# Token tower: graph embedding, tanh recurrence, mixture of experts, attention, routed FFN

A Trainium2 kernel in raw Bass, and a series of changes to it. Each change is traced through the code, then its result is given.

The kernel handles 64 sequences of 128 tokens as `NG` = 16 groups of four, with one program per engine inside a `Block`. In the first loop, `body`, four stages with lags 0 to 3 work on different groups in the same trip; the second loop, `tail`, does attention and the final routed feed-forward with lags 0 and 1, and `run` unrolls the first and last trips around a `Fori`. The running result of every group stays in `H`, matmul outputs pass through eight PSUM banks, and the sync engine loads the inputs and stores each finished group. Counting semaphores order the engines against one another; `hold` is a `wait_ge` that adds a `nop` when its count depends on a loop variable.

## The inputs

The reference program's inputs, by name, type and shape:

~~~text
x: int32 [64, 128]
L0_tok_emb_table: float32 [129, 64]
L0_tok_W_in: float32 [64, 64]
L0_tok_b_oah: float32 [64]
L0_attn_W_ih: float32 [64, 64]
L0_attn_W_hh: float32 [64, 64]
L0_attn_b_ih: float32 [64]
L0_attn_b_hh: float32 [64]
L0_ffn_gate_w: float32 [64, 8]
L0_ffn_gate_b: float32 [8]
L0_ffn_W1: float32 [8, 64, 128]
L0_ffn_b1: float32 [8, 128]
L0_ffn_W2: float32 [8, 128, 64]
L0_ffn_b2: float32 [8, 64]
L1_ffn_router_w: float32 [32, 64]
L1_ffn_router_b: float32 [32]
L1_ffn_W1: float32 [32, 64, 16]
L1_ffn_b1: float32 [32, 16]
L1_ffn_W2: float32 [32, 16, 64]
L1_ffn_b2: float32 [32, 64]
~~~

## The kernel

This version passes the check below. Parts that the changes do not touch are left out, as marked.

~~~python
import concourse.bass as bass
from concourse import mybir
from contextlib import ExitStack
def lm_tower_kernel(nc, tok, tok_cols, weights, diag_b2, emb_last, out, COLS):
    fp32, bf16, fp16, i32 = (mybir.dt.float32, mybir.dt.bfloat16, mybir.dt.float16, mybir.dt.int32)
    ALU = mybir.AluOpType
    ACT = mybir.ActivationFunctionType
    AX = mybir.AxisListType
    P = 128
    B, T = tok.shape
    D = 64
    HALF = P // 2
    VROWS = T + 1
    GS = 4
    NG = B // GS
    GT = GS * T
    GD = GS * D
    E1, H1 = 8, 128
    E2, H2 = 32, 16
    CH = E2 * H2 // P
    WS = 256.0
    BIG = 2.0 ** 100
    EPS_LN = 1e-5
    EPS_NORM_SQ = 1e-24
    LAG_N, LAG_R, LAG_M = 1, 2, 3
    ctx = ExitStack()
    with ctx:
        def sb(name, shape, dt):
            return ctx.enter_context(nc.sbuf_tensor(name, shape, dt))
        def bank(name):
            return ctx.enter_context(nc.psum_tensor(name, [P, 512], fp32))
        def sem(name):
            return ctx.enter_context(nc.semaphore(name))
        W = sb("W", [P, COLS["_total"]], fp32)
        def w(name):
            a, n = COLS[name]
            return W[:, a:a + n]
# ... lines 38 to 77 left out
        pos_dram = nc.dram_tensor("pos_scratch", [B, T], bf16, kind="Internal").ap()
        H = sb("H", [P, NG * GD], fp32)
        XS = sb("XS", [P, NG * GT], fp16)
        CW = sb("CW", [P, NG * GS * E1], fp32)
# ... lines 82 to 112 left out
        LN = ("rnn", "moe", "att", "ffn")
# ... lines 114 to 119 left out
        expS = sb("expS", [P, GS, T], fp32)
        rden = sb("rden", [P, GS], fp32)
        ctxn = sb("ctxn", [P, GS, D], fp32)
        x4 = sb("x4", [P, GS, D], fp32)
        x4_parts = sb("x4_parts", [P, GS, 2, D], fp16)
        xs4 = sb("xs4", [P, GT], fp16)
        rlog = sb("rlog", [P, GS, E2], fp32)
        req = sb("req", [P, GS, E2], fp32)
        rmax = sb("rmax", [P, 2, GS], fp32)
        route = sb("route", [P, GS, 3, E2], bf16)
        routeT = sb("routeT", [3 * E2, GT], bf16)
        f1 = sb("f1", [P, CH, GT], fp32)
        ps_xp = bank("ps_xp")
        ps_t = bank("ps_t")
        ps_r = bank("ps_r")
        ps_up = [bank(f"ps_up{i}") for i in range(2)]
        ps_dn = [bank(f"ps_dn{i}") for i in range(2)]
        ps_x = bank("ps_x")
        ps_th = ps_t[:, 0:256].bitcast(fp16)
        ps_rh = ps_r[:, 0:256].bitcast(fp16)
        ps_rb = ps_r[:, 0:256].bitcast(bf16)
        w_ld, tok_ld, pos_st, grp_ld, out_st = (sem(n) for n in ("w_ld", "tok_ld", "pos_st", "grp_ld", "out_st"))
        consts, ids, prep, prep_a, pos_steps = (sem(n) for n in ("consts", "ids", "prep", "prep_a", "pos_steps"))
        onehot_rdy, graph_rdy, pe_mm, peT_rdy, sq_rdy, ss_rdy, pool_t, win_rdy = (sem(n) for n in (
            "onehot_rdy", "graph_rdy", "pe_mm", "peT_rdy", "sq_rdy", "ss_rdy", "pool_t", "win_rdy"))
        hn_mm, hn_rdy, gath_mm, gath_steps, h1_rdy = (sem(n) for n in (
            "hn_mm", "hn_rdy", "gath_mm", "gath_steps", "h1_rdy"))
        x1_rdy, x1T_mm, x1T_rdy, xp_mm, step_mm, state_rdy, back_mm = (sem(n) for n in (
            "x1_rdy", "x1T_mm", "x1T_rdy", "xp_mm", "step_mm", "state_rdy", "back_mm"))
        ln_bn = {k: sem(f"ln_bn_{k}") for k in LN}
        ln_mv = {k: sem(f"ln_mv_{k}") for k in LN}
        ln_ve = {k: sem(f"ln_ve_{k}") for k in LN}
        ln_rs = {k: sem(f"ln_rs_{k}") for k in LN}
        h2_rdy, x2_rdy, hi2_rdy, x2p_rdy, xsT_mm, xs_rdy, logit_mm, logit_rdy = (sem(n) for n in (
            "h2_rdy", "x2_rdy", "hi2_rdy", "x2p_rdy", "xsT_mm", "xs_rdy", "logit_mm", "logit_rdy"))
        ldiff_rdy, lexp_rdy, top_steps, cw_rdy, cwT_mm, cwT_rdy, b2_mm, h2b_rdy = (sem(n) for n in (
            "ldiff_rdy", "lexp_rdy", "top_steps", "cw_rdy", "cwT_mm", "cwT_rdy", "b2_mm", "h2b_rdy"))
        up_mm, gelu_rdy, dn_mm, prod_rdy, sum_a, sum_b = (sem(n) for n in (
            "up_mm", "gelu_rdy", "dn_mm", "prod_rdy", "sum_a", "sum_b"))
        x3_rdy, x3T_mm, x3T_rdy, s_mm, exp_rdy, ctx_mm, den_rdy, ctx_rdy, h4_rdy = (sem(n) for n in (
            "x3_rdy", "x3T_mm", "x3T_rdy", "s_mm", "exp_rdy", "ctx_mm", "den_rdy", "ctx_rdy", "h4_rdy"))
        x4_rdy, hi4_rdy, x4p_rdy, xs4T_mm, xs4_rdy, rlog_mm, rt_steps, route_rdy = (sem(n) for n in (
            "x4_rdy", "hi4_rdy", "x4p_rdy", "xs4T_mm", "xs4_rdy", "rlog_mm", "rt_steps", "route_rdy"))
        routeT_mm, routeT_rdy, f1_mm, f1_act, f1_dve, f2_mm, fin_rdy = (sem(n) for n in (
            "routeT_mm", "routeT_rdy", "f1_mm", "f1_act", "f1_dve", "f2_mm", "fin_rdy"))
        TOP_STEPS = 11
        RT_STEPS = 5
        def Hg(g):
            return H[:, bass.ts(g, GD)]
        def Hg3(g):
            return Hg(g).rearrange("p (s d) -> p s d", s=GS)
        def over_d(ap):
            return ap.unsqueeze(2).broadcast_to([ap.shape[0], GS, D])
        def over_e(ap, e):
            return ap.unsqueeze(2).broadcast_to([P, GS, e])
        def over_s(ap, rows, n):
            return ap.unsqueeze(1).broadcast_to([rows, GS, n])
        def wait_pos(eng, s, v):
            if not isinstance(v, int) or v > 0:
                eng.wait_ge(s, v)
        def hold(eng, s, v):
            eng.wait_ge(s, v)
            if not isinstance(v, int):
                eng.nop(nofuse=True)
        def run(program, lags):
            eng, body = program
            top = max(lags)
            def on(i):
                return [i - lag if 0 <= i - lag < NG else None for lag in lags]
            for i in range(top + 1):
                body(*on(i))
            with eng.Fori(top + 1, NG) as i:
                body(*[i - lag if lag else i for lag in lags])
            for i in range(NG, NG + top):
                body(*on(i))
        block = ctx.enter_context(nc.Block())
        @block.sync
        def _(sp):
            sp.dma_start(tok_i[:, :], tok).then_inc(tok_ld, 16)
            sp.dma_start(tok_ci[:, :], tok_cols).then_inc(tok_ld, 16)
            sp.dma_start(W[:, :], weights).then_inc(w_ld, 16)
            sp.dma_start(emb129[:, :], emb_last).then_inc(w_ld, 16)
            sp.dma_start(b2diag[:, :], diag_b2).then_inc(w_ld, 16)
            sp.wait_ge(pos_steps, 8)
            sp.dma_start(pos_dram, pos_h[:, :]).then_inc(pos_st, 16)
            sp.wait_ge(pos_st, 16)
            tok_flat = tok.rearrange("b t -> (b t)")
            pos_flat = pos_dram.rearrange("b t -> (b t)")
            def load_group(g):
                sp.dma_start(tok_b[:, bass.ts(g, GT)], tok_flat[bass.ts(g, GT)].partition_broadcast(P)).then_inc(grp_ld, 16)
                sp.dma_start(pos_b[:, bass.ts(g, GT)], pos_flat[bass.ts(g, GT)].partition_broadcast(P)).then_inc(grp_ld, 16)
            load_group(0)
            with sp.Fori(1, NG) as g:
                sp.wait_ge(grp_ld, g * 32)
                load_group(g)
            out_v = out.rearrange("b t d -> t b d")
            with sp.Fori(0, NG) as g:
                sp.wait_ge(fin_rdy, g + 1)
                sp.dma_start(out_v[:, bass.ts(g, GS), :], Hg3(g)).then_inc(out_st, 16)
            sp.wait_ge(out_st, 16 * NG)
        @block.gpsimd
        def _(pool):
            pool.memset(ident[:, :], 0.0)
            pool.memset(own[:, :], 0.0)
            pool.memset(later[:, :], 1.0)
            pool.memset(e_base[:, :], 2.718281828459045)
            pool.memset(neg_half[:, :], -0.5)
            pool.memset(whh_bd[:, :], 0.0)
            pool.memset(state[:, :, :], 0.0)
            pool.memset(hn[:, :, :], 1.0)
            pool.memset(x3[:, :, :], 1.0)
# ... lines 231 to 237 left out
                               pattern=[[-1, P]], channel_multiplier=1)
            pool.affine_select(out=later[:, :], in_=later[:, :], compare_op=ALU.is_ge, fill=0.0, base=0,
                               pattern=[[-1, T]], channel_multiplier=1).then_inc(ids, 1)
            for k in range(3):
                pool.wait_ge(ids, k + 1)
                o = own[k * E2:(k + 1) * E2, :].rearrange("p (e h) -> p e h", h=H2)
                pool.affine_select(out=o, in_=o, compare_op=ALU.not_equal, fill=1.0, base=0,
                                   pattern=[[-1, E2], [0, H2]], channel_multiplier=1).then_inc(ids, 1)
            pool.wait_ge(ids, 4)
            pool.tensor_copy(ident_h[:, :], ident[:, :])
            pool.tensor_copy(ident_b[:, :], ident[:, :]).then_inc(ids, 1)
            def rstd_of(k, g):
                hold(pool, ln_mv[k], g + 1)
                pool.tensor_scalar(ve[k][:, :], mv[k][:, :, 1], EPS_LN, None, ALU.add).then_inc(ln_ve[k], 1)
                pool.wait_ge(ln_ve[k], g + 1)
                pool.tensor_tensor(rstd[k][:, :], ve[k][:, :], neg_half[:, :], ALU.pow).then_inc(ln_rs[k], 1)
            def body(t, n, r, m):
                if r is not None:
                    rstd_of("moe", r)
                if t is not None:
                    pool.wait_ge(peT_rdy, t + 1)
                    pool.tensor_tensor(pe_sq[:, :], peT[:, :], peT[:, :], ALU.mult).then_inc(sq_rdy, 1)
                    hold(pool, ss_rdy, t + 1)
                    pool.tensor_scalar(pe_sc[:, :], pe_ss[:, :], EPS_NORM_SQ, None, ALU.max).then_inc(pool_t, 1)
                    pool.wait_ge(pool_t, t * 2 + 1)
                    pool.tensor_tensor(pe_rn[:, :], pe_sc[:, :], neg_half[0:D, :], ALU.pow).then_inc(pool_t, 1)
                    pool.wait_ge(pool_t, t * 2 + 2)
                    pool.wait_ge(hn_mm, t)
                    pool.tensor_tensor(w_in_n[:, :, :], over_s(w("w_in")[0:D, :], D, D), over_d(pe_rn[:, :]),
                                       ALU.mult).then_inc(win_rdy, 1)
                if r is not None:
                    pool.wait_ge(ldiff_rdy, r + 1)
                    pool.tensor_tensor(lexp[:, :, :].rearrange("p s e -> p (s e)"), e_base[:, :],
                                       ldiff[:, :, :].rearrange("p s e -> p (s e)"), ALU.pow).then_inc(lexp_rdy, 1)
                def sums(p):
                    k = p % 2
                    if p:
                        pool.wait_ge(sum_b, m * 4 + p)
                    else:
                        pool.wait_ge(h2b_rdy, m + 1)
                    hold(pool, prod_rdy, m * 4 + (p + 1))
                    pool.tensor_tensor(Hg3(m), Hg3(m), prod[:, k, :, 0, :], ALU.add).then_inc(sum_a, 1)
                    hold(pool, sum_a, m * 4 + (p + 1))
                    pool.tensor_tensor(Hg3(m), Hg3(m), prod[:, k, :, 1, :], ALU.add).then_inc(sum_b, 1)
                if m is not None:
                    sums(0)
                    sums(1)
                if t is not None:
                    rstd_of("rnn", t)
                if m is not None:
                    sums(2)
                    sums(3)
            run((pool, body), (0, LAG_N, LAG_R, LAG_M))
            def tail(a, f):
                if a is not None:
                    rstd_of("att", a)
                if f is not None:
                    rstd_of("ffn", f)
            run((pool, tail), (0, 1))
        @block.scalar
        def _(act):
            def body(t, n, r, m):
                def gelu(e):
                    act.wait_ge(up_mm, m * 8 + (e + 1))
                    if not isinstance(m, int) or m * 8 + e - 3 > 0:
                        act.wait_ge(dn_mm, m * 8 + (e - 3))
                    act.activation(hT[:, e % 4, :], ps_up[e % 2][:, :], ACT.Gelu, bias=w("b1")[:, e:e + 1],
                                   scale=1.0 / WS).then_inc(gelu_rdy, 1)
                def tanh(k):
                    act.wait_ge(step_mm, n * 4 + (k + 1))
                    if k == 0:
                        wait_pos(act, back_mm, n)
                    act.activation(state[:, k, :], ps_xp[:, k * HALF:(k + 1) * HALF], ACT.Tanh,
                                   bias=rnn_bias[:, :]).then_inc(state_rdy, 1)
                if n is not None:
                    act.wait_ge(x1T_mm, n + 1)
                    wait_pos(act, xp_mm, n)
                    act.activation(x1T[:, :], ps_t[0:D, :], ACT.Copy).then_inc(x1T_rdy, 1)
                if m is not None:
                    gelu(0)
                    gelu(1)
                if n is not None:
                    tanh(0)
                if t is not None:
                    act.wait_ge(pe_mm, t + 1)
                    act.activation(peT[:, :], ps_t[0:D, :], ACT.Copy).then_inc(peT_rdy, 1)
                if r is not None:
                    act.wait_ge(xsT_mm, r + 1)
                    act.activation(XS[:, bass.ts(r, GT)], ps_rh, ACT.Copy).then_inc(xs_rdy, 1)
                if n is not None:
                    tanh(1)
                if m is not None:
                    gelu(2)
                if n is not None:
                    tanh(2)
                if m is not None:
                    gelu(3)
                if t is not None:
                    act.wait_ge(hn_mm, t + 1)
                    wait_pos(act, gath_mm, t)
                    act.activation(hn[:, :, 0:D], ps_t[:, 0:GD].rearrange("p (s d) -> p s d", s=GS),
                                   ACT.Copy).then_inc(hn_rdy, 1)
                if n is not None:
                    tanh(3)
                if m is not None:
                    gelu(4)
                    gelu(5)
                if r is not None:
                    act.wait_ge(cwT_mm, r + 1)
                    act.activation(cwT[:, :], ps_r[0:GS * E1, 0:P], ACT.Copy).then_inc(cwT_rdy, 1)
                if m is not None:
                    gelu(6)
                    gelu(7)
            act.wait_ge(prep, 1)
            run((act, body), (0, LAG_N, LAG_R, LAG_M))
            def tail(a, f):
                def relu(c):
                    act.wait_ge(f1_mm, f * 4 + (c + 1))
                    wait_pos(act, f2_mm, f)
                    act.activation(f1[:, c, :], ps_up[c % 2][:, :] if c < 2 else ps_dn[c % 2][:, :], ACT.Relu,
                                   scale=1.0 / WS).then_inc(f1_act, 1)
                if a is not None:
                    act.wait_ge(x3T_mm, a + 1)
                    act.activation(x3T[:, :], ps_t[0:D, :], ACT.Copy).then_inc(x3T_rdy, 1)
                if f is not None:
                    act.wait_ge(xs4T_mm, f + 1)
                    wait_pos(act, f1_mm, f * 4)
                    act.activation(xs4[:, :], ps_rh, ACT.Copy).then_inc(xs4_rdy, 1)
                if a is not None:
                    act.wait_ge(s_mm, a + 1)
                    wait_pos(act, ctx_mm, a)
                    act.activation(expS[:, :, :].rearrange("p s t -> p (s t)"), ps_t[:, :], ACT.Exp,
                                   scale=float(D) ** -0.5).then_inc(exp_rdy, 1)
                if f is not None:
                    act.wait_ge(routeT_mm, f + 1)
                    act.activation(routeT[:, :], ps_rb[0:3 * E2, :], ACT.Copy).then_inc(routeT_rdy, 1)
                    relu(0)
                    relu(2)
            run((act, tail), (0, 1))
        @block.tensor
        def _(pe):
            pe.wait_ge(ids, 5)
            pe.wait_ge(w_ld, 48)
            pe.wait_ge(prep, 1)
            def body(t, n, r, m):
                def up(e):
                    if not isinstance(m, int) or m * 8 + e - 1 > 0:
                        pe.wait_ge(gelu_rdy, m * 8 + (e - 1))
                    if e == 0:
                        pe.wait_ge(xs_rdy, m + 1)
                    xs = XS[:, bass.ts(m, GT)]
                    pe.matmul(ps_up[e % 2][:, :], w1_hi[:, e * H1:(e + 1) * H1], xs, start=True, stop=False)
                    pe.matmul(ps_up[e % 2][:, :], w1_lo[:, e * H1:(e + 1) * H1], xs, start=False,
                              stop=True).then_inc(up_mm, 1)
                def down(e):
                    pe.wait_ge(gelu_rdy, m * 8 + (e + 1))
                    p = e // 2
                    if e % 2 == 0 and (not isinstance(m, int) or m * 4 + p - 1 > 0):
                        pe.wait_ge(prod_rdy, m * 4 + (p - 1))
                    for s in range(GS):
                        c = s * 2 * D + (e % 2) * D
                        last = pe.matmul(ps_dn[p % 2][:, c:c + D], hT[:, e % 4, s * T:(s + 1) * T],
                                         w("w2")[:, e * D:(e + 1) * D], start=True, stop=True)
                    last.then_inc(dn_mm, 1)
                def step(k):
                    if k:
                        pe.wait_ge(state_rdy, n * 4 + k)
                    prev = (k - 1) % GS
                    pe.matmul(ps_xp[:, k * HALF:(k + 1) * HALF], whh_bd[:, :], state[:, prev, :], start=False,
                              stop=True, skip_group_check=True).then_inc(step_mm, 1)
                if n is not None:
                    hold(pe, x1_rdy, n + 1)
                    for s in range(GS):
                        last = pe.transpose(ps_t[0:D, s * T:(s + 1) * T], x1[:, s, :], ident[:, :])
                    last.then_inc(x1T_mm, 1)
                if m is not None:
                    up(0)
                    up(1)
                if n is not None:
                    pe.wait_ge(x1T_rdy, n + 1)
                    if not isinstance(n, int) or n > 0:
                        hold(pe, state_rdy, n * 4)
                    xin = x1T[:, :].rearrange("p (s c t) -> p c s t", s=GS, c=2)
                    for c in range(2):
                        last = pe.matmul(ps_xp[c * HALF:(c + 1) * HALF, 0:GS * HALF], w("w_ih")[0:D, :], xin[:, c],
                                         start=True, stop=False, skip_group_check=True)
                    last.then_inc(xp_mm, 1)
                    step(0)
                if t is not None:
                    pe.wait_ge(onehot_rdy, t + 1)
                    if n is not None:
                        pe.wait_ge(x1T_rdy, n + 1)
                    pe.matmul(ps_t[0:D, :], w("emb"), onehot[:, :], start=True, stop=False)
                    pe.matmul(ps_t[0:D, :], emb129[:, :], onehot129[:, :], start=False, stop=True).then_inc(pe_mm, 1)
# ... lines 432 to 444 left out
                if r is not None:
                    pe.wait_ge(xs_rdy, r + 1)
                    for s in range(GS):
                        x = XS[:, bass.ds(r * GT + s * T, T)]
                        pe.matmul(ps_r[:, s * E1:(s + 1) * E1], x, gate_hi[:, :], start=True, stop=False)
                        last = pe.matmul(ps_r[:, s * E1:(s + 1) * E1], x, gate_lo[:, :], start=False, stop=True)
# ... lines 451 to 478 left out
                    pe.transpose(ps_r[0:GS * E1, 0:P], cw_now[:, :],
                                 ident[:, :]).then_inc(cwT_mm, 1)
                if m is not None:
                    up(6)
                    down(5)
                if r is not None:
                    pe.wait_ge(cwT_rdy, r + 1)
                    pe.matmul(ps_r[:, 0:GD], cwT[:, :], b2diag[:, :], start=True, stop=True).then_inc(b2_mm, 1)
                if m is not None:
                    up(7)
                    down(6)
                if n is not None:
                    if r is not None:
                        pe.wait_ge(h2b_rdy, r + 1)
                    hold(pe, state_rdy, n * 4 + 4)
                    for k in range(GS):
                        for c in range(2):
                            h = slice(c * HALF, (c + 1) * HALF)
                            last = pe.matmul(ps_r[h, k * D:(k + 1) * D], state[h, k, :], ident[h, h],
                                             start=True, stop=True)
                    last.then_inc(back_mm, 1)
                if m is not None:
                    down(7)
            run((pe, body), (0, LAG_N, LAG_R, LAG_M))
            def tail(a, f):
                if a is not None:
                    wait_pos(pe, ctx_rdy, a)
                    hold(pe, x3_rdy, a + 1)
                    for s in range(GS):
                        last = pe.transpose(ps_t[0:D, s * T:(s + 1) * T], x3[:, s, 0:D], ident[:, :])
                    last.then_inc(x3T_mm, 1)
                if f is not None:
                    pe.wait_ge(x4p_rdy, f + 1)
                    for s in range(GS):
                        last = pe.transpose(ps_rh[:, s * T:(s + 1) * T],
                                            x4_parts[:, s, :, :].rearrange("p a d -> p (a d)"), ident_h[:, :])
                    last.then_inc(xs4T_mm, 1)
                if a is not None:
                    pe.wait_ge(x3T_rdy, a + 1)
                    for s in range(GS):
# ... lines 519 to 534 left out
                if f is not None:
# ... lines 536 to 541 left out
                    for c in range(CH):
# ... lines 543 to 551 left out
                        pe.matmul(dst, f1_lo[:, cols], xs4[:, :], start=False, stop=True).then_inc(f1_mm, 1)
                    wait_pos(pe, fin_rdy, f)
                    for s in range(GS):
                        pe.matmul(ps_x[:, s * D:(s + 1) * D], routeT[:, s * T:(s + 1) * T], f2_bias[:, :],
                                  start=(s == 0), stop=False, skip_group_check=True)
                    for c in range(CH):
# ... lines 558 to 561 left out
                        for s in range(GS):
                            last = pe.matmul(ps_x[:, s * D:(s + 1) * D], f1[:, c, s * T:(s + 1) * T],
                                             w("f2")[:, c * D:(c + 1) * D], start=False, stop=(c == CH - 1),
                                             skip_group_check=True)
# ... lines 566 to 568 left out
        def _(dve):
            steps = {"pos": 0, "prep": 0}
            def link(ins, s, key):
                steps[key] += 1
                ins.then_inc(s, 1)
                dve.wait_ge(s, steps[key])
            dve.wait_ge(tok_ld, 32)
            dve.wait_ge(consts, 1)
            link(dve.tensor_scalar(mask_r[:, :], tok_i[:, :], 0.0, None, ALU.not_equal), pos_steps, "pos")
            link(dve.reduce_sum(length[:, :], mask_r[:, :], AX.X), pos_steps, "pos")
            link(dve.tensor_scalar(pos_a[:, :], t_row[:, :], -1.0, length[:, :], ALU.mult, ALU.add), pos_steps, "pos")
            link(dve.tensor_scalar(pos_n[:, :], pos_a[:, :], 0.0, float(VROWS), ALU.is_lt, ALU.mult), pos_steps, "pos")
            link(dve.tensor_tensor(pos_w[:, :], pos_a[:, :], pos_n[:, :], ALU.add), pos_steps, "pos")
            link(dve.tensor_scalar(tok_z[:, :], tok_ci[:, :], 0.0, 0.5, ALU.is_equal, ALU.mult), pos_steps, "pos")
            link(dve.tensor_tensor(tok_c[:, :], tok_ci[:, :], tok_z[:, :], ALU.add), pos_steps, "pos")
            link(dve.tensor_tensor(pos_h[:, :], pos_w[:, :], mask_r[:, :], ALU.mult), pos_steps, "pos")
            dve.wait_ge(w_ld, 48)
            dve.wait_ge(ids, 5)
            for h in range(2):
                q = slice(h * HALF, (h + 1) * HALF)
                dve.tensor_copy(whh_bd[q, q], w("w_hh")[q, :])
            def halves(hi, lo, name):
                link(dve.tensor_scalar(w(name), w(name), WS, None, ALU.mult), prep_a, "prep")
                link(dve.tensor_copy(hi[:, :], w(name)), prep_a, "prep")
                link(dve.tensor_tensor(lo[:, :], w(name), hi[:, :], ALU.subtract), prep_a, "prep")
            halves(w1_hi, w1_lo, "w1")
            halves(gate_hi, gate_lo, "gate")
            halves(rout_hi, rout_lo, "rout")
            halves(f1_hi, f1_lo, "f1")
            q = [slice(k * E2, (k + 1) * E2) for k in range(3)]
            link(dve.scalar_tensor_tensor(out=part[:, :], in0=w("f1b")[0:3 * E2, :], scalar=WS, in1=own[:, :],
                                          op0=ALU.mult, op1=ALU.mult), prep_a, "prep")
            link(dve.tensor_scalar(own[0:E2, :], own[0:E2, :], -1.0, BIG, ALU.add, ALU.mult), prep_a, "prep")
            link(dve.tensor_copy(f1_pick[:, :], part[:, :]), prep_a, "prep")
            link(dve.tensor_tensor(part2[:, :], part[:, :], f1_pick[:, :], ALU.subtract), prep_a, "prep")
# ... lines 604 to 606 left out
            link(dve.tensor_copy(f1_pick[q[2], :], part[q[2], :]), prep_a, "prep")
            link(dve.tensor_tensor(f1_pick[q[0], :], f1_pick[q[0], :], own[q[0], :], ALU.add), prep_a, "prep")
            fb = w("f2b")[0:3 * E2, :]
            link(dve.tensor_copy(f2_bias[:, :], fb), prep_a, "prep")
# ... lines 611 to 614 left out
            link(dve.tensor_copy(f2_bias[q[2], :], bpart[q[2], :]), prep_a, "prep")
            dve.tensor_tensor(rnn_bias[:, :], w("b_ih"), w("b_hh"), ALU.add).then_inc(prep, 1)
            def stats_of(k, g, after=None):
                if after is not None:
                    hold(dve, after, g + 1)
                for s in range(GS):
                    last = dve.bn_stats(bn[k][:, s, :], Hg(g)[:, s * D:(s + 1) * D])
                last.then_inc(ln_bn[k], 1)
                hold(dve, ln_bn[k], g + 1)
                for s in range(GS):
                    last = dve.bn_aggr(mv[k][:, s, :], bn[k][:, s, :])
                last.then_inc(ln_mv[k], 1)
            def normalise(k, g, dst):
                dve.wait_ge(ln_rs[k], g + 1)
                for s in range(GS):
                    last = dve.tensor_scalar(dst[:, s, 0:D], Hg(g)[:, s * D:(s + 1) * D], mv[k][:, s, 0:1],
                                             rstd[k][:, s:s + 1], ALU.subtract, ALU.mult)
                return last
            def split(x, parts, g, hi_sem, x_sem):
                dve.wait_ge(x_sem, g + 1)
                dve.tensor_copy(parts[:, :, 0, :], x[:, :, :]).then_inc(hi_sem, 1)
                dve.wait_ge(hi_sem, g + 1)
                return dve.tensor_tensor(parts[:, :, 1, :], x[:, :, :], parts[:, :, 0, :], ALU.subtract)
            def body(t, n, r, m):
                def weigh(p):
                    dve.wait_ge(dn_mm, m * 8 + (2 * p + 2))
                    if not isinstance(m, int) or m * 4 + p - 1 > 0:
                        dve.wait_ge(sum_b, m * 4 + (p - 1))
                    cw = CW[:, bass.ts(m, GS * E1)].rearrange("p (s e) -> p s e", s=GS)[:, :, 2 * p:2 * p + 2]
                    dve.tensor_tensor(prod[:, p % 2, :, :, :],
                                      ps_dn[p % 2][:, :].rearrange("p (s k d) -> p s k d", s=GS, k=2),
                                      cw.unsqueeze(3).broadcast_to([P, GS, 2, D]), ALU.mult).then_inc(prod_rdy, 1)
                if r is not None:
                    dve.wait_ge(back_mm, r + 1)
                    dve.tensor_tensor(Hg(r), ps_r[:, 0:GD], Hg(r), ALU.add).then_inc(h2_rdy, 1)
                    stats_of("moe", r, h2_rdy)
                if t is not None:
                    dve.wait_ge(grp_ld, t * 32 + 32)
                    wait_pos(dve, pe_mm, t)
                    pos = pos_b[:, bass.ts(t, GT)]
# ... lines 655 to 663 left out
                if t is not None:
                    dve.wait_ge(sq_rdy, t + 1)
                    dve.tensor_reduce(pe_ss[:, :], pe_sq[:, :].rearrange("p (s t) -> p s t", s=GS), AX.X,
                                      ALU.add).then_inc(ss_rdy, 1)
                    wait_pos(dve, gath_mm, t)
                    for s in range(GS):
# ... lines 670 to 679 left out
                if t is not None:
                    sums = ps_t[:, 0:GS * (D + 1)].rearrange("p (s d) -> p s d", s=GS)
                    dve.wait_ge(gath_mm, t + 1)
                    dve.tensor_scalar(deg[:, :], sums[:, :, D], 1.0, None, ALU.max).then_inc(gath_steps, 1)
                    dve.wait_ge(gath_steps, t * 3 + 1)
                    dve.reciprocal(rdeg[:, :], deg[:, :]).then_inc(gath_steps, 1)
                    dve.wait_ge(gath_steps, t * 3 + 2)
                    dve.tensor_tensor(gath[:, :, :], sums[:, :, 0:D], over_d(rdeg[:, :]), ALU.mult).then_inc(gath_steps, 1)
                    dve.wait_ge(gath_steps, t * 3 + 3)
                    dve.tensor_tensor(Hg3(t), gath[:, :, :], over_s(w("b_oah"), P, D), ALU.add).then_inc(h1_rdy, 1)
                    stats_of("rnn", t, h1_rdy)
                if r is not None:
                    dve.wait_ge(b2_mm, r + 1)
                    dve.tensor_tensor(Hg(r), ps_r[:, 0:GD], Hg(r), ALU.add).then_inc(h2b_rdy, 1)
                if t is not None:
                    wait_pos(dve, x1T_mm, t)
                    normalise("rnn", t, x1).then_inc(x1_rdy, 1)
                if m is not None:
                    weigh(3)
            def route_top2(r):
                k = [0]
                def step(ins):
                    k[0] += 1
                    ins.then_inc(top_steps, 1)
                    dve.wait_ge(top_steps, r * TOP_STEPS + k[0])
                dve.wait_ge(logit_mm, r + 1)
                dve.scalar_tensor_tensor(out=logit[:, :, :], in0=ps_r[:, 0:GS * E1].rearrange("p (s e) -> p s e", s=GS),
                                         scalar=1.0 / WS, in1=over_s(w("gate_b"), P, E1), op0=ALU.mult,
                                         op1=ALU.add).then_inc(logit_rdy, 1)
                dve.wait_ge(logit_rdy, r + 1)
                step(dve.tensor_reduce(lmax[:, 0, :], logit[:, :, :], AX.X, ALU.max))
# ... lines 711 to 735 left out
            def tail(a, f):
                if a is not None:
                    if isinstance(a, int) and a == 0:
                        dve.wait_ge(sum_b, 4 * NG)
                    stats_of("att", a)
                if f is not None:
                    stats_of("ffn", f, h4_rdy)
                if a is not None:
                    wait_pos(dve, ctx_mm, a)
                    normalise("att", a, x3).then_inc(x3_rdy, 1)
                if f is not None:
                    normalise("ffn", f, x4).then_inc(x4_rdy, 1)
                    split(x4, x4_parts, f, hi4_rdy, x4_rdy).then_inc(x4p_rdy, 1)
                    dve.wait_ge(rlog_mm, f + 1)
                    dve.scalar_tensor_tensor(out=rlog[:, :, :], in0=ps_r[:, 0:GS * E2].rearrange("p (s e) -> p s e", s=GS),
                                             scalar=1.0 / WS, in1=over_s(w("rout_b"), P, E2), op0=ALU.mult,
                                             op1=ALU.add).then_inc(rt_steps, 1)
                    dve.wait_ge(rt_steps, f * RT_STEPS + 1)
                    dve.tensor_reduce(rmax[:, 0, :], rlog[:, :, :], AX.X, ALU.max).then_inc(rt_steps, 1)
                    dve.wait_ge(rt_steps, f * RT_STEPS + 2)
                    dve.tensor_tensor(req[:, :, :], rlog[:, :, :], over_e(rmax[:, 0, :], E2),
                                      ALU.is_equal).then_inc(rt_steps, 1)
                    dve.wait_ge(rt_steps, f * RT_STEPS + 3)
                    dve.tensor_tensor(rlog[:, :, :], req[:, :, :], rank32[:, :, :], ALU.mult).then_inc(rt_steps, 1)
                    dve.wait_ge(rt_steps, f * RT_STEPS + 4)
                    dve.tensor_reduce(rmax[:, 1, :], rlog[:, :, :], AX.X, ALU.max).then_inc(rt_steps, 1)
                    dve.wait_ge(rt_steps, f * RT_STEPS + 5)
                    wait_pos(dve, routeT_mm, f)
                    for k in range(3):
                        last = dve.tensor_tensor(route[:, :, k, :], rlog[:, :, :], over_e(rmax[:, 1, :], E2), ALU.is_equal)
                    last.then_inc(route_rdy, 1)
                if a is not None:
                    sums = ps_t[:, 0:GS * (D + 1)].rearrange("p (s d) -> p s d", s=GS)
                    dve.wait_ge(ctx_mm, a + 1)
                    dve.reciprocal(rden[:, :], sums[:, :, D]).then_inc(den_rdy, 1)
                    dve.wait_ge(den_rdy, a + 1)
                    dve.tensor_tensor(ctxn[:, :, :], sums[:, :, 0:D], over_d(rden[:, :]), ALU.mult).then_inc(ctx_rdy, 1)
                    dve.wait_ge(ctx_rdy, a + 1)
                    dve.tensor_tensor(Hg3(a), ctxn[:, :, :], Hg3(a), ALU.add).then_inc(h4_rdy, 1)
                if f is not None:
                    for c in (1, 3):
                        dve.wait_ge(f1_mm, f * 4 + (c + 1))
                        dve.tensor_scalar(f1[:, c, :], (ps_up[1] if c < 2 else ps_dn[1])[:, :], 1.0 / WS, 0.0, ALU.mult,
                                          ALU.max).then_inc(f1_dve, 1)
                    dve.wait_ge(f2_mm, f + 1)
                    dve.scalar_tensor_tensor(out=Hg3(f), in0=ps_x[:, 0:GD].rearrange("p (s d) -> p s d", s=GS),
                                             scalar=0.0, in1=Hg3(f), op0=ALU.max, op1=ALU.add).then_inc(fin_rdy, 1)
            run((dve, tail), (0, 1))
def kernel(**inputs):
    import numpy as _np
    import concourse.bacc as _bacc
    from concourse import mybir as _mybir
    from concourse.bass_utils import run_bass_kernel_spmd as _run
    x = {k: _np.ascontiguousarray(v) for k, v in inputs.items()}
    P = 128
    up, down = x["L0_ffn_W1"], x["L0_ffn_W2"]
    f_up, f_down = x["L1_ffn_W1"], x["L1_ffn_W2"]
    def twice(a):
        return _np.concatenate([a, a], 0)
    def every(a):
        return _np.tile(a.reshape(1, -1), (P, 1))
    def four(a):
        return _np.tile(a, (4, 1))
    pieces = {
        "emb": x["L0_tok_emb_table"][:P],
        "w_in": twice(x["L0_tok_W_in"].T),
        "w_ih": twice(x["L0_attn_W_ih"].T),
        "w_hh": twice(x["L0_attn_W_hh"].T),
        "b_ih": twice(x["L0_attn_b_ih"].reshape(-1, 1)),
        "b_hh": twice(x["L0_attn_b_hh"].reshape(-1, 1)),
        "b_oah": every(x["L0_tok_b_oah"]),
        "w1": twice(up.transpose(1, 0, 2).reshape(64, -1)),
        "b1": x["L0_ffn_b1"].T,
        "w2": down.transpose(1, 0, 2).reshape(P, -1),
        "gate": twice(x["L0_ffn_gate_w"]),
        "gate_b": every(x["L0_ffn_gate_b"]),
        "rout": twice(x["L1_ffn_router_w"].T),
        "rout_b": every(x["L1_ffn_router_b"]),
        "f1": twice(f_up.transpose(1, 0, 2).reshape(64, -1)),
        "f1b": every(x["L1_ffn_b1"]),
        "f2": f_down.reshape(4, P, 64).transpose(1, 0, 2).reshape(P, -1),
        "f2b": four(x["L1_ffn_b2"]),
    }
    cols, at = {}, 0
    for name, piece in pieces.items():
        cols[name] = (at, piece.shape[1])
        at += piece.shape[1]
    cols["_total"] = at
    weights = _np.ascontiguousarray(_np.concatenate(list(pieces.values()), 1))
    b2 = x["L0_ffn_b2"]
    b2_diag = _np.zeros((32, 256), b2.dtype)
    for s in range(4):
        b2_diag[8 * s:8 * s + 8, 64 * s:64 * s + 64] = b2
    arrays = {
        "tok": x["x"],
        "tok_cols": _np.ascontiguousarray(x["x"].T),
        "weights": weights,
        "diag_b2": b2_diag,
        "emb_last": _np.ascontiguousarray(x["L0_tok_emb_table"][P:]),
    }
    nc = _bacc.Bacc("TRN2", target_bir_lowering=False, num_devices=1)
    args = [nc.dram_tensor(n, a.shape, _mybir.dt.from_np(a.dtype), kind="ExternalInput").ap() for n, a in arrays.items()]
    out = nc.dram_tensor("out", (64, 128, 64), _mybir.dt.float32, kind="ExternalOutput").ap()
    lm_tower_kernel(nc, *args, out, cols)
    r = _run(nc, [arrays], core_ids=[0])
    return r.results[0]["out"]
~~~

## The check

Each version is built for the chip and then run in the instruction-level simulator with its race detector on. The run must end, and the outputs must be finite and agree with the reference within bounds. A version can fail by a data race (a PSUM bank conflict among them), a semaphore race, a deadlock, NaN or inf, wrong values, a read of memory that it has not written, or a refusal by the build. The simulator fills memory that was never written with NaN and refuses most reads of bytes that still belong to an earlier tile.

## Change 1, to the kernel above

~~~diff
--- before.py
+++ after.py
@@ -129,6 +129,7 @@
         route = sb("route", [P, GS, 3, E2], bf16)
         routeT = sb("routeT", [3 * E2, GT], bf16)
         f1 = sb("f1", [P, CH, GT], fp32)
+        fin = sb("fin", [P, 2, GS, D], fp32)
         ps_xp = bank("ps_xp")
         ps_t = bank("ps_t")
         ps_r = bank("ps_r")
@@ -205,13 +206,10 @@
             sp.wait_ge(pos_st, 16)
             tok_flat = tok.rearrange("b t -> (b t)")
             pos_flat = pos_dram.rearrange("b t -> (b t)")
-            def load_group(g):
+            with sp.Fori(0, NG) as g:
+                sp.wait_ge(grp_ld, g * 32)
                 sp.dma_start(tok_b[:, bass.ts(g, GT)], tok_flat[bass.ts(g, GT)].partition_broadcast(P)).then_inc(grp_ld, 16)
                 sp.dma_start(pos_b[:, bass.ts(g, GT)], pos_flat[bass.ts(g, GT)].partition_broadcast(P)).then_inc(grp_ld, 16)
-            load_group(0)
-            with sp.Fori(1, NG) as g:
-                sp.wait_ge(grp_ld, g * 32)
-                load_group(g)
             out_v = out.rearrange("b t d -> t b d")
             with sp.Fori(0, NG) as g:
                 sp.wait_ge(fin_rdy, g + 1)
@@ -778,8 +776,13 @@
                         dve.tensor_scalar(f1[:, c, :], (ps_up[1] if c < 2 else ps_dn[1])[:, :], 1.0 / WS, 0.0, ALU.mult,
                                           ALU.max).then_inc(f1_dve, 1)
                     dve.wait_ge(f2_mm, f + 1)
-                    dve.scalar_tensor_tensor(out=Hg3(f), in0=ps_x[:, 0:GD].rearrange("p (s d) -> p s d", s=GS),
-                                             scalar=0.0, in1=Hg3(f), op0=ALU.max, op1=ALU.add).then_inc(fin_rdy, 1)
+                    if not isinstance(f, int) or f > 1:
+                        dve.wait_ge(out_st, f * 16 - 16)
+                    out_slot(f)
+            def out_slot(f):
+                dve.scalar_tensor_tensor(out=fin[:, bass.ds(f % 2, 1), :, :].rearrange("p a s d -> p (a s) d"),
+                                         in0=ps_x[:, 0:GD].rearrange("p (s d) -> p s d", s=GS), scalar=0.0,
+                                         in1=Hg3(f), op0=ALU.max, op1=ALU.add).then_inc(fin_rdy, 1)
             run((dve, tail), (0, 1))
 def kernel(**inputs):
     import numpy as _np
~~~

The change adds a two-slot buffer `fin` that `out_slot` fills with the final result in place of `Hg3(f)`, adds a `dve` wait on `out_st`, and folds `load_group` into one loop. Two things are to be checked: whether the `out_v` store reads the buffer whose completion `fin_rdy` announces, and whether the `out_st` wait leaves a `fin` slot free before `out_slot` writes it again.

`out_slot` writes `fin[:, bass.ds(f % 2, 1), :, :]`, and its increment of `fin_rdy` announces that buffer. The store behind `sp.wait_ge(fin_rdy, g + 1)` is unchanged and still sends `Hg3(g)`, which `tail` last writes when it adds `ctxn`. The final stage therefore never reaches `out`. That fault shows only when outputs are compared, after the run.

The slot wait is met earlier, during the run. At `f` = 2 it asks for `out_st` at 2 * 16 - 16 = 16, meant as the store of group 0. The two earlier `out_slot` calls bring `fin_rdy` to 2, and the store loop waits on nothing but `fin_rdy`, so the stores of groups 0 and 1 can both be in flight, each adding 16. The Trainium skill's page "DMA: Bandwidth & Descriptors" states that the DMA engines post these increments independently, so two transfers sharing a semaphore can fill one count together.

A value of 16 thus does not identify store 0. No store reads `fin`, so this ambiguity alone would spoil no bytes on a chip, but the wait is a semaphore race.

Verdict: it fails with a semaphore race.

Result: the version failed with a semaphore race.

~~~text
SemaphoreRace: DVE (I-2880) waits for semaphore $104 out_st >= 16, which can be met by SP (I-102) (incremented it to 16) and also by SP (I-102) (incremented it to 32): on hardware the wait may pass after either.
~~~

## Change 2, to the kernel above

~~~diff
--- before.py
+++ after.py
@@ -205,13 +205,10 @@
             sp.wait_ge(pos_st, 16)
             tok_flat = tok.rearrange("b t -> (b t)")
             pos_flat = pos_dram.rearrange("b t -> (b t)")
-            def load_group(g):
+            with sp.Fori(0, NG) as g:
+                sp.wait_ge(grp_ld, g * 32)
                 sp.dma_start(tok_b[:, bass.ts(g, GT)], tok_flat[bass.ts(g, GT)].partition_broadcast(P)).then_inc(grp_ld, 16)
                 sp.dma_start(pos_b[:, bass.ts(g, GT)], pos_flat[bass.ts(g, GT)].partition_broadcast(P)).then_inc(grp_ld, 16)
-            load_group(0)
-            with sp.Fori(1, NG) as g:
-                sp.wait_ge(grp_ld, g * 32)
-                load_group(g)
             out_v = out.rearrange("b t d -> t b d")
             with sp.Fori(0, NG) as g:
                 sp.wait_ge(fin_rdy, g + 1)
@@ -376,7 +373,7 @@
             run((act, tail), (0, 1))
         @block.tensor
         def _(pe):
-            pe.wait_ge(ids, 5)
+            pe.wait_ge(ids, 2)
             pe.wait_ge(w_ld, 48)
             pe.wait_ge(prep, 1)
             def body(t, n, r, m):
@@ -406,7 +403,7 @@
                     pe.matmul(ps_xp[:, k * HALF:(k + 1) * HALF], whh_bd[:, :], state[:, prev, :], start=False,
                               stop=True, skip_group_check=True).then_inc(step_mm, 1)
                 if n is not None:
-                    hold(pe, x1_rdy, n + 1)
+                    pe.wait_ge(x1_rdy, n + 1)
                     for s in range(GS):
                         last = pe.transpose(ps_t[0:D, s * T:(s + 1) * T], x1[:, s, :], ident[:, :])
                     last.then_inc(x1T_mm, 1)
~~~

The change folds `load_group` into one loop from group 0, lowers the tensor engine's opening `ids` wait from 5 to 2, and replaces `hold` on `x1_rdy` with a plain wait. Two things are to be checked: whether `ident`, `ident_h` and `ident_b` are complete before the tensor engine reads them, and whether the first transpose of each group reads `x1` only after `normalise` has written it.

The printed increments of `ids` are five: one on the `later` select, three on the `own` selects, and one on the copy into `ident_b`, issued after the copy into `ident_h`. The Trainium skill's page "GPSIMD Engine Reference" states that an instruction completes when all eight cores are done and that a core finishes its share of one instruction before the next, so 5 covers both copies and the `ident` they read. The tensor engine now asks for 2, but `pe.wait_ge(prep, 1)` follows. `prep` rises on the `rnn_bias` add, which the vector engine issues behind its own `dve.wait_ge(ids, 5)`. `prep` at 1 therefore implies `ids` at 5.

`normalise` issues four `tensor_scalar` writes to `x1`, and the last raises `x1_rdy`; the Vector queue is strict FIFO. The plain wait keeps the count `n + 1`, and the dropped `nop` signalled nothing. Group n+1 cannot overwrite `x1` early, because its `normalise` follows a wait for `x1T_mm` at n+1.

In the folded load loop, g = 0 waits for 0 and later groups wait for `g * 32`, as they did.

Verdict: it passes the check.

Result: the version passed the check.

## Change 3, to the kernel above

~~~diff
--- before.py
+++ after.py
@@ -247,7 +247,7 @@
             pool.tensor_copy(ident_h[:, :], ident[:, :])
             pool.tensor_copy(ident_b[:, :], ident[:, :]).then_inc(ids, 1)
             def rstd_of(k, g):
-                hold(pool, ln_mv[k], g + 1)
+                pool.wait_ge(ln_mv[k], g + 1)
                 pool.tensor_scalar(ve[k][:, :], mv[k][:, :, 1], EPS_LN, None, ALU.add).then_inc(ln_ve[k], 1)
                 pool.wait_ge(ln_ve[k], g + 1)
                 pool.tensor_tensor(rstd[k][:, :], ve[k][:, :], neg_half[:, :], ALU.pow).then_inc(ln_rs[k], 1)
@@ -257,7 +257,7 @@
                 if t is not None:
                     pool.wait_ge(peT_rdy, t + 1)
                     pool.tensor_tensor(pe_sq[:, :], peT[:, :], peT[:, :], ALU.mult).then_inc(sq_rdy, 1)
-                    hold(pool, ss_rdy, t + 1)
+                    pool.wait_ge(ss_rdy, t + 1)
                     pool.tensor_scalar(pe_sc[:, :], pe_ss[:, :], EPS_NORM_SQ, None, ALU.max).then_inc(pool_t, 1)
                     pool.wait_ge(pool_t, t * 2 + 1)
                     pool.tensor_tensor(pe_rn[:, :], pe_sc[:, :], neg_half[0:D, :], ALU.pow).then_inc(pool_t, 1)
@@ -271,6 +271,7 @@
                                        ldiff[:, :, :].rearrange("p s e -> p (s e)"), ALU.pow).then_inc(lexp_rdy, 1)
                 def sums(p):
                     k = p % 2
+                    pool.wait_ge(prod_rdy, m * 4 + (p + 1))
                     if p:
                         pool.wait_ge(sum_b, m * 4 + p)
                     else:
~~~

The change turns the gpsimd holds on `ln_mv` and `ss_rdy` into plain waits and adds a wait on `prod_rdy` at the head of `sums`, keeping the later hold. Two things are to be checked: whether the `tensor_scalar` reads of `mv` and `pe_ss` follow their `dve` writes, and whether `weigh` can always satisfy the added `prod_rdy` wait without needing later gpsimd work.

`mv[k]` is written by four `bn_aggr` instructions in `stats_of`, the last of which raises `ln_mv[k]`; the Vector queue is strict FIFO. `pool.wait_ge(ln_mv[k], g + 1)` asks for the increment of group g, the count the hold used. `pe_ss` is written by one `tensor_reduce`, which raises `ss_rdy`, and gpsimd waits for `t + 1`. Each `tensor_scalar` read therefore follows its write. The dropped `nop` instructions raised no semaphore and touched no data.

The added wait asks for `prod_rdy` at `m * 4 + (p + 1)`, the count of the hold kept below it. Between the two stand only waits on `sum_b` or `h2b_rdy`, so no gpsimd instruction is held back that was not held already. `weigh(p)` needs `sum_b` at `m * 4 + (p - 1)`: for p = 2 and 3 that is given by `sums(0)` and `sums(1)`, and for p = 0 and 1 by `sums(2)` and `sums(3)` of the previous group, all earlier in gpsimd order. `weigh(3)` also follows `normalise("rnn", t, x1)`, whose `ln_rs` comes from `rstd_of("rnn", t)`, placed before `sums(2)`. No circle closes.

Verdict: it passes the check.

Result: the version passed the check.

## Change 4, to the kernel above

~~~diff
--- before.py
+++ after.py
@@ -488,9 +488,9 @@
                     up(7)
                     down(6)
                 if n is not None:
+                    pe.wait_ge(state_rdy, n * 4 + 4)
                     if r is not None:
                         pe.wait_ge(h2b_rdy, r + 1)
-                    hold(pe, state_rdy, n * 4 + 4)
                     for k in range(GS):
                         for c in range(2):
                             h = slice(c * HALF, (c + 1) * HALF)
@@ -502,8 +502,8 @@
             run((pe, body), (0, LAG_N, LAG_R, LAG_M))
             def tail(a, f):
                 if a is not None:
+                    pe.wait_ge(x3_rdy, a + 1)
                     wait_pos(pe, ctx_rdy, a)
-                    hold(pe, x3_rdy, a + 1)
                     for s in range(GS):
                         last = pe.transpose(ps_t[0:D, s * T:(s + 1) * T], x3[:, s, 0:D], ident[:, :])
                     last.then_inc(x3T_mm, 1)
~~~

The change moves the tensor engine's waits on `state_rdy` and `x3_rdy` ahead of those on `h2b_rdy` and `ctx_rdy` and issues them without the `nop` of `hold`. Two things are to be checked: whether the matmuls into `ps_r` read `state` only after `tanh(3)` has written it, and whether the tail's transposes read `x3` only after `normalise` has written it.

The matmuls that raise `back_mm` read `state[h, k, :]` for all four k. Each `tanh` of the scalar engine raises `state_rdy` once, so `n * 4 + 4` is the increment of `tanh(3)` of group n, and the strict FIFO Scalar queue puts the other three before it. That wait now precedes the one on `h2b_rdy`, but no tensor instruction lies between them, so the matmuls still start only when both are met. `tanh(0)` of the next group waits for `back_mm` at n + 1, so `state` is not overwritten under them.

`x3[:, s, 0:D]` is written by the four `tensor_scalar` instructions of `normalise("att", a, x3)`, whose last one raises `x3_rdy`; the transposes wait for `a + 1`. Asking for this before `ctx_rdy` at `a` cannot block: in vector order the `ctx_rdy` increment of group a-1 lies in the previous trip's attention part, ahead of this `normalise`. The latter waits for `ctx_mm` at `a`, which the tensor engine raised for earlier groups. The omitted `nop` instructions signalled nothing, so both reads keep their writers in front.

Verdict: it passes the check.

Result: the version passed the check.
